# A change to a kernel

A Trainium2 kernel in raw Bass. Each change is traced through the code before it is run; then its result is given, and at the end why.

## The inputs

From the reference program:

~~~python
kernel_name = 'mk_early_fusion_d2_tok_img256_r4_790b95'
~~~

The reference program's inputs, by name, type and shape:

~~~text
x: float32 [4, 1, 1024, 64]
txt: float32 [4, 77, 64]
L0_tok_d_gamma_batched: float32 [1024, 1024]
L0_tok_Wq: float32 [64, 64]
L0_tok_bq: float32 [64]
L0_tok_Wk: float32 [64, 64]
L0_tok_bk: float32 [64]
L0_tok_Wv: float32 [64, 64]
L0_tok_bv: float32 [64]
L0_tok_Wo: float32 [64, 64]
L0_tok_bo: float32 [64]
L0_tok_prelu_a: float32 []
L0_attn_Wf: float32 [64, 512]
L0_attn_Uf: float32 [128, 512]
L0_attn_bf: float32 [512]
L0_attn_Wb: float32 [64, 512]
L0_attn_Ub: float32 [128, 512]
L0_attn_bb: float32 [512]
L0_attn_Wd: float32 [256, 512]
L0_attn_Ud: float32 [128, 512]
L0_attn_bd: float32 [512]
L0_attn_Wo: float32 [128, 64]
L0_attn_bo: float32 [64]
L0_ffn_Wr: float32 [64, 64]
L0_ffn_br: float32 [64]
L0_ffn_W1: float32 [64, 64, 128]
L0_ffn_b1: float32 [64, 128]
L0_ffn_W2: float32 [64, 128, 64]
L0_ffn_b2: float32 [64, 64]
L1_attn_W: float32 [64, 64]
L1_attn_a: float32 [128, 1]
L1_ffn_attention_mask: float32 [8, 1, 1, 1024]
L1_ffn_wr: float32 [64, 1]
L1_ffn_br: float32 [1]
L1_ffn_w1: float32 [64, 256]
L1_ffn_b1: float32 [256]
L1_ffn_w2: float32 [256, 64]
L1_ffn_b2: float32 [64]
~~~

## The kernel

This version passes the check below. Parts that the changes do not touch are left out, as marked.

~~~python
from contextlib import ExitStack
import concourse.bass as bass
import concourse.mybir as mybir
F32 = mybir.dt.float32
BF16 = mybir.dt.bfloat16
F16 = mybir.dt.float16
U32 = mybir.dt.uint32
I32 = mybir.dt.int32
ACT = mybir.ActivationFunctionType
ALU = mybir.AluOpType
AX = mybir.AxisListType
P = 128
B = 4
T_IMG = 1024
T_TXT = 77
T = T_IMG + T_TXT
D = 64
T_TILES = -(-T // P)
T_PAD = T_TILES * P
IMG_TILES = T_IMG // P
# ... lines 21 to 23 left out
BANK = 512
EPS = 1e-5
H = 128
GATES = 4
GROUP = 4
# ... lines 29 to 31 left out
FRONT = BODY
# ... lines 33 to 38 left out
        self.eng, self.sem, self.n = eng, sem, 0
# ... lines 40 to 43 left out
def setup_constants(nc, sb, c):
# ... lines 45 to 49 left out
    with nc.semaphore("zeroed") as zeroed, nc.semaphore("selected") as selected, nc.Block() as block:
        @block.gpsimd
        def _(pool):
            pool.memset(c["ident"][:, :], 0.0).then_inc(zeroed, 1)
            pool.memset(c["ident_bf"][:, :], 0.0).then_inc(zeroed, 1)
            pool.memset(c["R"][:, :, :, :], 0.0)
            pool.memset(c["ones_row"][:, :], 1.0)
            pool.wait_ge(zeroed, 2)
            for m in (c["ident"], c["ident_bf"]):
                pool.affine_select(out=m[:, :], in_=m[:, :], compare_op=ALU.not_equal, fill=1.0,
                                   base=0, pattern=[[-1, P]], channel_multiplier=1).then_inc(selected, 1)
def token_mixer(nc, a, c):
    ctx = ExitStack()
    with ctx:
        def sb(name, shape, dt=F32):
            return ctx.enter_context(nc.sbuf_tensor(name, shape, dt))
        def sem(name):
            return ctx.enter_context(nc.semaphore(name))
        HALVES = T_IMG // BANK
        R, ident, ones_row = c["R"], c["ident"], c["ones_row"]
        gamma = sb("gamma", [P, IMG_TILES, T_IMG])
        gammaT = sb("gammaT", [P, IMG_TILES, T_IMG])
        x = sb("x_rows", [P, B, IMG_TILES, D])
        xT = sb("x_cols", [D, 2, T_IMG])
        qT = sb("qT", [D, 2, T_IMG])
        kT = sb("kT", [D, 2, T_IMG])
# ... lines 76 to 78 left out
        y = sb("y_rows", [P, IMG_TILES * D])
        neg = sb("y_neg", [P, IMG_TILES * D])
        w = {n: sb("tok_" + n, [D, D]) for n in ("Wq", "Wk", "Wv", "Wo")}
        bq, bk = sb("tok_bq", [D, 1]), sb("tok_bk", [D, 1])
        bv, bo = sb("tok_bv", [P, D]), sb("tok_bo", [P, D])
        slope = sb("tok_slope", [P, 1])
        ps_a = ctx.enter_context(nc.psum_tensor("tok_a", [P, HALVES, BANK], F32))
        ps_b = ctx.enter_context(nc.psum_tensor("tok_b", [P, HALVES, BANK], F32))
        ps_ret = ctx.enter_context(nc.psum_tensor("tok_ret", [D, HALVES, BANK], F32))
# ... lines 88 to 94 stand in the diff
        ret_filled, ret_emptied = sem("ret_filled"), sem("ret_emptied")
# ... lines 96 to 104 stand in the diff
            sp.dma_start(x[:, :, :, :].rearrange("p b k d -> p (b k) d"),
                         a["x"].rearrange("b o (k p) d -> p (b o k) d", p=P)).then_inc(loaded_x, 16)
            for n in w:
                sp.dma_start(w[n][:, :], a["L0_tok_" + n]).then_inc(loaded_w, 16)
            sp.dma_start(bq[:, :], a["L0_tok_bq"].rearrange("(d o) -> d o", o=1)).then_inc(loaded_w, 16)
            sp.dma_start(bk[:, :], a["L0_tok_bk"].rearrange("(d o) -> d o", o=1)).then_inc(loaded_w, 16)
            sp.dma_start(bv[:, :], a["L0_tok_bv"].partition_broadcast(P)).then_inc(loaded_w, 16)
# ... lines 112 to 148 stand in the diff
                                             start=True, stop=True)
                        return last
                    fill(turn(b, i), project)
                if b:
                    pe.wait_ge(v_emptied, b)
                for k in range(IMG_TILES):
# ... lines 155 to 166 stand in the diff
                    last.then_inc(applied, 1)
                    return last
                for s in range(IMG_TILES):
                    def scores(ps):
                        for h in range(HALVES):
# ... lines 172 to 178 stand in the diff
                pe.wait_ge(ret_emptied, b + 1)
                if b:
                    pe.wait_ge(y_done, b)
                for k in range(IMG_TILES):
                    last = pe.matmul(ps_y[:, k * D:(k + 1) * D], retT[:, k * P:(k + 1) * P], w["Wo"][:, :],
                                     start=True, stop=True, skip_group_check=True)
# ... lines 185 to 205 stand in the diff
        @block.vector
        def _(dve):
            chain = Link(dve, link)
            dve.wait_ge(loaded_w, 16 * 10)
            for b in range(B):
                dve.wait_ge(v_filled, b + 1)
# ... lines 212 to 218 stand in the diff
                    dve.tensor_tensor(scaled[:, s % 2, :], pair[n % 2][:, :, :].rearrange("p h n -> p (h n)"),
                                      gammaT[:, s, :], ALU.mult).then_inc(emptied, 1)
                dve.wait_ge(y_filled, b + 1)
                chain(dve.tensor_tensor(y[:, :].rearrange("p (k d) -> p k d", d=D),
                                        ps_y[:, :].rearrange("p (k d) -> p k d", d=D),
                                        bo[:, None, :].to_broadcast([P, IMG_TILES, D]), ALU.add))
                chain(dve.tensor_scalar(neg[:, :], y[:, :], 0.0, slope[:, :], ALU.min, ALU.mult))
                dve.scalar_tensor_tensor(R[:, b, 0:IMG_TILES, :].rearrange("p k d -> p (k d)"), y[:, :], 0.0,
                                         neg[:, :], ALU.max, ALU.add).then_inc(y_done, 1)
                dve.wait_ge(y_done, b + 1)
def layer_norm(nc, c, tag):
    ctx = ExitStack()
    with ctx:
        def sb(name, shape, dt=F32):
            return ctx.enter_context(nc.sbuf_tensor(name + tag, shape, dt))
        def sem(name):
            return ctx.enter_context(nc.semaphore(name + tag))
        R, XN, XT, ident = c["R"], c["XN"], c["XT"], c["ident"]
        rows = R[:, :, :, :].rearrange("p b k d -> p (b k) d")
# ... lines 238 to 242 left out
        ps = [ctx.enter_context(nc.psum_tensor(f"ln{i}{tag}", [P, BANK], F32)) for i in range(2)]
        link, var_done, root_done = sem("ln_link"), sem("var_done"), sem("root_done")
        normed, turned, moved = sem("normed"), sem("turned"), sem("moved")
        block = ctx.enter_context(nc.Block())
# ... lines 247 to 278 left out
        def _(act):
            act.wait_ge(var_done, 1)
            act.activation(root[:, :], var[:, :], ACT.Sqrt).then_inc(root_done, 1)
            for n in range(TURNS):
                act.wait_ge(turned, n + 1)
                act.activation(XT[:, n * TURN * P:(n + 1) * TURN * P], ps[n % 2][:, :], ACT.Copy).then_inc(moved, 1)
            act.wait_ge(moved, TURNS)
def split_weight(dve, chain, parts, src, scratch, small=None):
# ... lines 287 to 295 left out
class Stream:
    def __init__(self, nc, ctx, tag, reverse):
        def sb(name, shape, dt=F32):
            return ctx.enter_context(nc.sbuf_tensor(name + tag, shape, dt))
        def sem(name):
            return ctx.enter_context(nc.semaphore(name + tag))
# ... lines 302 to 323 left out
    def slot(self, k):
# ... lines 325 to 402 left out
def lstm(nc, a, c):
    ctx = ExitStack()
    with ctx:
        def sb(name, shape, dt=F32, ctx=ctx):
            return ctx.enter_context(nc.sbuf_tensor(name, shape, dt))
        R, XT = c["R"], c["XT"]
        COLS = FRONT + T_PAD
# ... lines 410 to 415 left out
        with ExitStack() as fin:
            def sem(name):
                return fin.enter_context(nc.semaphore(name))
# ... lines 419 to 421 left out
            ps = [fin.enter_context(nc.psum_tensor(f"dec_out{i}", [P, BANK], F32)) for i in range(2)]
            loaded, scaled, filled, added, link = sem("lo"), sem("sc"), sem("fi"), sem("ad"), sem("li")
            block = fin.enter_context(nc.Block())
            rows = R[:, :, :, :].rearrange("p b k d -> p (b k) d")
            columns = hist[:, :, :].rearrange("p b t -> p (b t)")
            @block.sync
            def _(sp):
                sp.dma_start(w_out[:, :], a["L0_attn_Wo"]).then_inc(loaded, 16)
                sp.dma_start(b_out[:, :], a["L0_attn_bo"].partition_broadcast(P)).then_inc(loaded, 16)
            @block.tensor
            def _(pe):
                pe.wait_ge(scaled, 1)
                for n in range(TURNS):
                    if n >= 2:
                        pe.wait_ge(added, n - 1)
# ... lines 437 to 440 left out
                    last.then_inc(filled, 1)
            @block.vector
            def _(dve):
# ... lines 444 to 447 left out
                for n in range(TURNS):
                    m = min(TURN, N_TILES - n * TURN)
                    part = rows[:, n * TURN:n * TURN + m, :]
                    dve.wait_ge(filled, n + 1)
                    dve.tensor_tensor(part, part, ps[n % 2][:, 0:m * D].rearrange("p (k d) -> p k d", d=D), ALU.add)\
                       .then_inc(added, 1)
                dve.wait_ge(added, TURNS)
def encoder(nc, a, c, ctx, h_last, COLS):
    def sb(name, shape, dt=F32, ctx=ctx):
        return ctx.enter_context(nc.sbuf_tensor(name, shape, dt))
# ... lines 458 to 463 left out
    bias = [sb(f"bias{d}", [P, GATES * H], BF16) for d in range(2)]
    pick = sb("pick", [P, GROUP * B], BF16)
    with ExitStack() as prep:
# ... lines 467 to 471 left out
        loaded, link = (prep.enter_context(nc.semaphore(n)) for n in ("enc_loaded", "enc_link"))
        block = prep.enter_context(nc.Block())
        @block.sync
        def _(sp):
            for d, (wn, un, bn) in enumerate(names):
                sp.dma_start(u_raw[d][:, :], a[un]).then_inc(loaded, 16)
                for h in range(2):
                    sp.dma_start(w_raw[d][h * D:(h + 1) * D, :], a[wn]).then_inc(loaded, 16)
                sp.dma_start(b_raw[d][:, :], a[bn].partition_broadcast(P)).then_inc(loaded, 16)
        @block.vector
        def _(dve):
# ... lines 483 to 500 left out
            for d in range(2):
# ... lines 502 to 512 left out
                chain(dve.tensor_copy(bias[d][0:32, :], b_raw[d][0:32, :]))
                chain(dve.tensor_copy(bias[d][32:64, :], b_raw[d][32:64, :]))
                chain(dve.tensor_copy(bias[d][64:96, :], b_raw[d][64:96, :]))
                for q in (1, 2):
                    rows = slice(32 * q, 32 * q + 32)
                    for _ in range(q):
                        chain(dve.tensor_tensor(b_raw[d][rows, :], b_raw[d][rows, :], bias[d][rows, :], ALU.subtract))
                        chain(dve.tensor_copy(bias[d][rows, :], b_raw[d][rows, :]))
    streams = [Stream(nc, ctx, "_fwd", False), Stream(nc, ctx, "_bwd", True)]
    block = ctx.enter_context(nc.Block())
    @block.tensor
    def _(pe):
        def seed(d, group, first_t, gates):
            s = streams[d]
            base = FRONT + first_t if d == 0 else FRONT + T - GROUP - first_t
            out_ifg = s.z_ifg[group % 2][:, 0:GROUP * 3 * B].rearrange("p (t n) -> p t n", t=GROUP)
            out_o = s.z_o[group % 2][:, 0:GROUP * B].rearrange("p (t n) -> p t n", t=GROUP)
            moving = [x[:, :, bass.ds(base, GROUP)].rearrange("p b t -> p t b") for x in (x12, x31)]
            for g in gates:
                out = out_ifg[:, :, g * B:(g + 1) * B] if g < 3 else out_o
                for i, m in enumerate((moving[0], moving[0], moving[1])):
# ... lines 534 to 545 left out
    def _(act):
        act.wait_ge(streams[0].tanh_done, 1)
        act.activation(h_last[:, 0, :], streams[0].tanh_c[:, :], ACT.Tanh)
        def step(t, k, j):
            for s in streams:
                s.act_step(act, t, k)
        time_loop(act, step)
# ... lines 553 to 576 left out
def decoder(nc, a, c, ctx, h_last, hist):
    def sb(name, shape, dt=F32):
        return ctx.enter_context(nc.sbuf_tensor(name, shape, dt))
    def sem(name):
        return ctx.enter_context(nc.semaphore(name))
# ... lines 582 to 584 left out
    with ExitStack() as prep:
        def psb(name, shape, dt=F32):
            return prep.enter_context(nc.sbuf_tensor(name, shape, dt))
# ... lines 588 to 594 left out
        ps = prep.enter_context(nc.psum_tensor("z_ps", [P, BANK], F32))
        loaded, link, scaled, made = (prep.enter_context(nc.semaphore(n)) for n in ("d_ld", "d_lk", "d_sc", "d_mk"))
        block = prep.enter_context(nc.Block())
        @block.sync
        def _(sp):
            sp.dma_start(u_raw[:, :], a["L0_attn_Ud"]).then_inc(loaded, 16)
            sp.dma_start(w_raw[:, :, :], a["L0_attn_Wd"].rearrange("(k p) n -> p k n", p=H)).then_inc(loaded, 16)
            with nc.allow_non_contiguous_dma(reason="512 biases, once"):
                sp.dma_start(b_raw[:, :], a["L0_attn_bd"].rearrange("(g p) -> p g", p=H)).then_inc(loaded, 16)
        @block.tensor
        def _(pe):
            pe.wait_ge(scaled, 1)
            for g in range(GATES):
                for k in range(2):
                    last = pe.matmul(ps[:, g * B:(g + 1) * B], w_raw[:, k, g * H:(g + 1) * H], h_last[:, k, :],
                                     start=(k == 0), stop=(k == 1), skip_group_check=True)
            last.then_inc(made, 1)
        @block.vector
        def _(dve):
# ... lines 614 to 628 left out
            chain(dve.tensor_tensor(z_full[:, :].rearrange("p (g b) -> p g b", b=B),
                                    ps[:, 0:GATES * B].rearrange("p (g b) -> p g b", b=B),
                                    b_raw[:, :, None].to_broadcast([H, GATES, B]), ALU.add))
            split_weight(dve, chain, [t[:, :] for t in z], z_full[:, :], z_rest[:, :])
    s = Stream(nc, ctx, "_dec", False)
    kept = sem("kept")
    block = ctx.enter_context(nc.Block())
    def full(t, k):
        return recent[:, k // GROUP % 2, :, k % GROUP]
    @block.tensor
    def _(pe):
        def seed(group, which=(0, 1)):
            out_ifg = s.z_ifg[group % 2][:, 0:GROUP * 3 * B].rearrange("p (t n) -> p t n", t=GROUP)
            out_o = s.z_o[group % 2][:, 0:GROUP * B].rearrange("p (t n) -> p t n", t=GROUP)
            both = ((out_ifg, slice(0, 3 * B)), (out_o, slice(3 * B, 4 * B)))
            for out, cols in [both[w] for w in which]:
                for i in range(3):
                    m = z[i][:, None, cols].to_broadcast([H, GROUP, cols.stop - cols.start])
# ... lines 647 to 654 left out
    def _(act):
        act.wait_ge(s.tanh_done, 1)
        act.activation(s.h_full[:, :], s.tanh_c[:, :], ACT.Tanh)
        time_loop(act, lambda t, k, j: s.act_step(act, t, k))
# ... lines 659 to 673 left out
    def _(pool):
        for half in range(2):
            pool.memset(hist[:, 2 * half:2 * half + 2, T:], 0.0).then_inc(kept, 1)
        def keep(j, group, n):
            first = j * BODY + group * GROUP
            pool.wait_ge(s.full_done, first + n + 1)
            pool.tensor_copy(hist[:, :, bass.ds(first, n)], recent[:, group % 2, :, 0:n]).then_inc(kept, 1)
# ... lines 681 to 685 left out
E = 64
HID = 128
PAIRS = 2 * B * T
EXPERT_TILES = (PAIRS + E * (P - 1)) // P
BATCH = 4
BATCHES = 2 * -(-EXPERT_TILES // (2 * BATCH))
SLOT_TILES = BATCHES * BATCH
SLOTS = SLOT_TILES * P
SCRATCH_TILES = SLOT_TILES + 1
LEVELS = -(-(B * T) // P)
def scratch_arrays(nc, c):
    c["slots"] = [nc.dram_tensor(f"slots{k}", (SCRATCH_TILES * P, D), F32).ap() for k in range(2)]
    c["answers"] = nc.dram_tensor("answers", (SCRATCH_TILES * P, D), F32).ap()
def clear_scratch(eng, c, zeros, cleared):
    n = 0
    width = zeros.shape[1]
    for m in c["slots"]:
        flat = m.rearrange("(p k) d -> p (k d)", p=P)
        for at in range(0, SCRATCH_TILES * D, width):
            w = min(width, SCRATCH_TILES * D - at)
            eng.dma_start(flat[:, at:at + w], zeros[:, 0:w]).then_inc(cleared, 16)
            n += 1
    eng.dma_start(c["answers"][SLOTS:, :], zeros[:, 0:D]).then_inc(cleared, 16)
    return n + 1
def experts(nc, a, c):
    ctx = ExitStack()
    with ctx:
        def sb(name, shape, dt=F32, ctx=ctx):
            return ctx.enter_context(nc.sbuf_tensor(name, shape, dt))
        slot = sb("slot", [P, 2, N_TILES], U32)
        gate = sb("gate", [P, 2, N_TILES])
        combine = sb("combine", [P, N_TILES, E])
        owner = sb("owner", [1, SLOT_TILES], I32)
        route(nc, a, c, slot, gate, combine, owner)
        w1 = sb("w1_all", [D + 1, E, HID])
        w2 = sb("w2_all", [HID, E, D])
        scatter_rows(nc, a, c, slot, combine, w1, w2)
        run_experts(nc, c, owner, w1, w2)
        gather_answers(nc, c, slot, gate)
def route(nc, a, c, slot, gate, combine, owner):
    ctx = ExitStack()
    with ctx:
        def sb(name, shape, dt=F32):
            return ctx.enter_context(nc.sbuf_tensor(name, shape, dt))
        def sem(name):
            return ctx.enter_context(nc.semaphore(name))
# ... lines 732 to 742 left out
        before = sb("before", [P, P], BF16)
# ... lines 744 to 759 left out
        ps = [ctx.enter_context(nc.psum_tensor(f"route{i}", [P, BANK], F32)) for i in range(2)]
        loaded, built, filled, read = sem("r_loaded"), sem("r_built"), sem("r_filled"), sem("r_read")
        masks, link, exp_in, exp_out, sent = sem("masks"), sem("r_link"), sem("exp_in"), sem("exp_out"), sem("sent")
        block = ctx.enter_context(nc.Block())
# ... lines 764 to 766 left out
        def _(sp):
            sp.dma_start(wr[:, :], a["L0_ffn_Wr"]).then_inc(loaded, 16)
            sp.dma_start(br[:, :], a["L0_ffn_br"].partition_broadcast(P)).then_inc(loaded, 16)
            sp.wait_ge(sent, 1)
            with nc.allow_non_contiguous_dma(reason="one number per slot tile, once"):
                sp.dma_start(owner[0:1, 0:P], own_i[:, 0:1]).then_inc(loaded, 16)
                sp.dma_start(owner[0:1, P:SLOT_TILES], own_i[0:SLOT_TILES - P, 1:2]).then_inc(loaded, 16)
            sp.wait_ge(loaded, 64)
# ... lines 775 to 787 left out
        def _(pe):
            pe.wait_ge(loaded, 32)
            for n in range(TURNS):
# ... lines 791 to 796 left out
                last.then_inc(filled, 1)
            pe.wait_ge(masks, 1)
            for m in range(2 * TURNS):
# ... lines 800 to 802 left out
                pe.matmul(ps[(TURNS + m) % 2][:, 0:rhs.shape[1]], (before if m % 2 else ones)[:, :], rhs,
                          start=True, stop=True).then_inc(filled, 1)
        @block.scalar
        def _(act):
            act.wait_ge(exp_in, 1)
            act.activation(g2, g2, ACT.Exp).then_inc(exp_out, 1)
        @block.vector
        def _(dve):
# ... lines 811 to 817 left out
            for n in range(TURNS):
                k = len(range(N_TILES)[tiles(n)])
                dve.wait_ge(filled, n + 1)
# ... lines 821 to 845 left out
            for m in range(2 * TURNS):
                n = m // 2
                k = len(range(N_TILES)[tiles(n)])
                dve.wait_ge(filled, TURNS + m + 1)
                dve.tensor_copy((place if m % 2 else total)[:, tiles(n), :],
                                ps[(TURNS + m) % 2][:, 0:k * E].rearrange("p (k e) -> p k e", e=E)).then_inc(read, 1)
# ... lines 852 to 879 left out
            for k in range(2):
                chain(dve.tensor_tensor(room[:, :, :], place[:, :, :], hot[k][:, :, :], ALU.mult))
                chain(dve.tensor_reduce(slot_f[:, k, :], room[:, :, :], AX.X, ALU.add))
                rim = slot_f[:, k, T_TILES - 1::T_TILES]
                chain(dve.tensor_scalar(rim, rim, spare[:, :], None, ALU.add))
            chain(dve.tensor_copy(slot[:, :, :], slot_f[:, :, :]))
def scatter_rows(nc, a, c, slot, combine, w1, w2):
    ctx = ExitStack()
    with ctx:
        def sb(name, shape, dt=F32):
            return ctx.enter_context(nc.sbuf_tensor(name, shape, dt))
        def sem(name):
            return ctx.enter_context(nc.semaphore(name))
        rows = c["R"][:, :, :, :].rearrange("p b k d -> p (b k) d")
        XN, ident = c["XN"], c["ident"]
        b2 = sb("b2_all", [E, D])
        mixT = sb("mixT", [E, 2, BATCH * P])
        TURNS = N_TILES // BATCH
        psT = [ctx.enter_context(nc.psum_tensor(f"mixT{i}", [P, BANK], F32)) for i in range(2)]
        psO = [ctx.enter_context(nc.psum_tensor(f"mixO{i}", [P, BANK], F32)) for i in range(2)]
        loaded, weights = sem("s_loaded"), sem("s_weights")
        turned, moved, filled, added = sem("s_turned"), sem("s_moved"), sem("s_filled"), sem("s_added")
        done = [sem(f"scattered{k}") for k in range(2)]
        block = ctx.enter_context(nc.Block())
        @block.sync
        def _(sp):
            sp.dma_start(b2[:, :], a["L0_ffn_b2"]).then_inc(loaded, 16)
            sp.dma_start(w1[0:D, :, :], a["L0_ffn_W1"].rearrange("e d h -> d e h")).then_inc(weights, 16)
            sp.dma_start(w1[D:D + 1, :, :], a["L0_ffn_b1"].rearrange("(o e) h -> o e h", o=1)).then_inc(weights, 16)
            sp.dma_start(w2[:, :, :], a["L0_ffn_W2"].rearrange("e h d -> h e d")).then_inc(weights, 16)
            sp.wait_ge(weights, 48)
        @block.gpsimd
        def _(pool):
            for i in range(N_TILES):
                for k in range(2):
                    if i:
                        pool.wait_ge(done[k], 16 * i)
                    pool.indirect_dma_start(c["slots"][k], bass.IndirectOffsetOnAxis(ap=slot[:, k, i:i + 1], axis=0),
# ... lines 918 to 921 left out
        def _(pe):
            def turn(n):
                if n >= 2:
                    pe.wait_ge(moved, n - 1)
                for j in range(BATCH):
                    last = pe.transpose(psT[n % 2][0:E, j * P:(j + 1) * P], combine[:, n * BATCH + j, :], ident[:, :])
                last.then_inc(turned, 1)
            pe.wait_ge(loaded, 16)
            turn(0)
            for n in range(TURNS):
                if n + 1 < TURNS:
                    turn(n + 1)
                pe.wait_ge(moved, n + 1)
                if n >= 2:
                    pe.wait_ge(added, n - 1)
                for j in range(BATCH):
                    last = pe.matmul(psO[n % 2][:, j * D:(j + 1) * D], mixT[:, n % 2, j * P:(j + 1) * P], b2[:, :],
                                     start=True, stop=True, skip_group_check=True)
                last.then_inc(filled, 1)
        @block.scalar
        def _(act):
            for n in range(TURNS):
                act.wait_ge(turned, n + 1)
                if n >= 2:
                    act.wait_ge(filled, n - 1)
                act.activation(mixT[:, n % 2, :], psT[n % 2][0:E, :], ACT.Copy).then_inc(moved, 1)
        @block.vector
        def _(dve):
            for n in range(TURNS):
                part = rows[:, n * BATCH:(n + 1) * BATCH, :]
                dve.wait_ge(filled, n + 1)
                dve.tensor_tensor(part, part, psO[n % 2][:, 0:BATCH * D].rearrange("p (k d) -> p k d", d=D), ALU.add)\
                   .then_inc(added, 1)
            dve.wait_ge(added, TURNS)
def run_experts(nc, c, owner, w1, w2):
    ctx = ExitStack()
    with ctx:
        def sb(name, shape, dt=F32):
            return ctx.enter_context(nc.sbuf_tensor(name, shape, dt))
        def sem(name):
            return ctx.enter_context(nc.semaphore(name))
        ident = c["ident"]
        raw = [sb(f"raw{k}", [P, 2, BATCH, D]) for k in range(2)]
        rows = sb("slot_rows", [P, 2, BATCH, P])
        cols = sb("slot_cols", [D + 1, 2, BATCH * P])
        w1_now = sb("w1_now", [D + 1, 2, BATCH, HID])
        hid = sb("hid", [HID, 2, BATCH * P])
        res = sb("res", [P, 2, BATCH, D])
# ... lines 970 to 972 left out
        loaded = [sem(f"x_loaded{i}") for i in range(2)]
        added = sem("x_added")
# ... lines 975 to 977 left out
        hid_filled = sem("x_hid")
# ... lines 979 to 983 left out
        dst = c["answers"][0:SLOTS, :].rearrange("(n k p) d -> p n k d", p=P, k=BATCH)
        block = ctx.enter_context(nc.Block())
        def early(n):
            return isinstance(n, int) and n < 2
        def pipeline(eng, *parts):
            def turn(m, h):
                for lag, step in parts:
                    shift, half = divmod(h - lag, 2)
                    n = 2 * (m + shift) + half
                    if not isinstance(n, int) or 0 <= n < BATCHES:
                        step(n, half, m + shift)
# ... lines 995 to 1003 left out
        def _(sp):
            def load(n, h, m):
                if not early(n):
                    sp.wait_ge(added, n)
                for k in range(2):
                    sp.dma_start(raw[k][:, h, :, :], src[k][:, bass.ds(n, 1), :, :][:, 0, :, :])\
                      .then_inc(loaded[h], 16)
            pipeline(sp, (0, load))
        @block.vector
        def _(dve):
            def add(n, h, m):
# ... lines 1015 to 1017 left out
                dve.tensor_tensor(rows[:, h, :, 0:D], raw[0][:, h, :, :], raw[1][:, h, :, :], ALU.add).then_inc(added, 1)
            def relu(n, h, m):
                dve.wait_ge(hid_filled, n + 1)
# ... lines 1021 to 1036 stand in the diff
                pe.wait_ge(added, n + 2)
                if not early(n):
                    pe.wait_ge(moved, n - 1)
                for j in range(BATCH):
                    last = pe.transpose(psX[h][:, j * P:(j + 1) * P], rows[:, h, j, :], ident[:, :])
                last.then_inc(turned, 1)
            def hidden(n, h, m):
# ... lines 1044 to 1048 left out
                last.then_inc(hid_filled, 1)
# ... lines 1050 to 1060 left out
        def _(act):
            def move(n, h, m):
                act.wait_ge(turned, n + 1)
                if not early(n):
                    act.wait_ge(hid_filled, n - 1)
                act.activation(cols[0:D, h, :], psX[h][0:D, :], ACT.Copy).then_inc(moved, 1)
# ... lines 1067 to 1078 left out
def gather_answers(nc, c, slot, gate):
    ctx = ExitStack()
    with ctx:
        rows = c["R"][:, :, :, :].rearrange("p b k d -> p (b k) d")
# ... lines 1083 to 1085 left out
        fetched = [ctx.enter_context(nc.semaphore(f"fetched{i}")) for i in range(CHUNKS)]
        link = ctx.enter_context(nc.semaphore("g_link"))
        block = ctx.enter_context(nc.Block())
        @block.gpsimd
        def _(pool):
            for i in range(N_TILES):
                for k in range(2):
                    pool.indirect_dma_start(got[:, k, i, :], None, c["answers"],
                                            bass.IndirectOffsetOnAxis(ap=slot[:, k, i:i + 1], axis=0))\
                        .then_inc(fetched[i // PER], 16)
# ... lines 1096 to 1108 left out
def graph_attention(nc, a, c):
    ctx = ExitStack()
    with ctx:
        def sb(name, shape, dt=F32):
            return ctx.enter_context(nc.sbuf_tensor(name, shape, dt))
        def sem(name):
            return ctx.enter_context(nc.semaphore(name))
        XT, ident = c["XT"], c["ident"]
        rows = c["R"][:, :, :, :].rearrange("p b k d -> p (b k) d")
# ... lines 1118 to 1127 left out
        tmp = sb("ga_tmp", [P, T])
# ... lines 1129 to 1137 left out
        wide = ctx.enter_context(nc.psum_tensor("ga_wide", [P, len(CH), BANK], F32))
        ps = [ctx.enter_context(nc.psum_tensor(f"ga_ps{i}", [P, BANK], F32)) for i in range(2)]
        loaded, link = sem("ga_loaded"), sem("ga_link")
        filled, read = sem("ga_filled"), sem("ga_read")
# ... lines 1142 to 1145 left out
        block = ctx.enter_context(nc.Block())
        HT = 7
        H_TURNS = -(-N_TILES // HT)
# ... lines 1149 to 1153 left out
        def _(sp):
            sp.dma_start(w[:, 0:D], a["L1_attn_W"]).then_inc(loaded, 16)
            for i in range(2):
                sp.dma_start(av[:, i:i + 1], a["L1_attn_a"][i * D:(i + 1) * D, :]).then_inc(loaded, 16)
        @block.tensor
        def _(pe):
            pe.wait_ge(loaded, 48)
            pe.transpose(ps[0][0:D, 0:D], w[:, 0:D], ident[0:D, 0:D]).then_inc(filled, 1)
# ... lines 1162 to 1183 left out
            turn = 2 + H_TURNS
# ... lines 1185 to 1230 left out
        def _(dve):
# ... lines 1232 to 1261 left out
            turn = 2 + H_TURNS
# ... lines 1263 to 1278 left out
            for b in range(B):
# ... lines 1280 to 1288 left out
                turn = finish(b, turn)
FFN = 4 * D
KEPT = int(0.5 * T) - 1
def depths(nc, a, c):
    ctx = ExitStack()
    with ctx:
        def sb(name, shape, dt=F32):
            return ctx.enter_context(nc.sbuf_tensor(name, shape, dt))
        def sem(name):
            return ctx.enter_context(nc.semaphore(name))
        XT, XN, ident = c["XT"], c["XN"], c["ident"]
        rows = c["R"][:, :, :, :].rearrange("p b k d -> p (b k) d")
        HALVES = FFN // P
        wr, br = sb("md_wr", [D, 1]), sb("md_br", [P, 1])
        wr_rep = sb("md_rep", [D, P])
        w1, b1 = sb("md_w1", [D, FFN]), sb("md_b1", [P, HALVES])
        w2, b2 = sb("md_w2", [P, HALVES, D]), sb("md_b2", [P, D])
# ... lines 1306 to 1318 left out
        ps = [ctx.enter_context(nc.psum_tensor(f"md_ps{i}", [P, BANK], F32)) for i in range(2)]
# ... lines 1320 to 1322 left out
        loaded, link, built = sem("md_loaded"), sem("md_link"), sem("md_built")
        rep_done, filled, read = sem("md_rep_s"), sem("md_filled"), sem("md_read")
        cols_done, cleared = sem("md_cols"), sem("md_cleared")
        h_filled, h_read, y_filled, y_read = sem("md_hf"), sem("md_hr"), sem("md_yf"), sem("md_yr")
        block = ctx.enter_context(nc.Block())
        @block.sync
        def _(sp):
            sp.dma_start(wr[:, :], a["L1_ffn_wr"]).then_inc(loaded, 16)
            sp.dma_start(br[:, :], a["L1_ffn_br"].partition_broadcast(P)).then_inc(loaded, 16)
            sp.dma_start(w1[:, :], a["L1_ffn_w1"]).then_inc(loaded, 16)
            sp.dma_start(w2[:, :, :], a["L1_ffn_w2"].rearrange("(k p) d -> p k d", p=P)).then_inc(loaded, 16)
            sp.dma_start(b2[:, :], a["L1_ffn_b2"].partition_broadcast(P)).then_inc(loaded, 16)
            with nc.allow_non_contiguous_dma(reason="256 biases, once"):
                sp.dma_start(b1[:, :], a["L1_ffn_b1"].rearrange("(k p) -> p k", p=P)).then_inc(loaded, 16)
        @block.gpsimd
        def _(pool):
            for m in (earlier, later):
                pool.memset(m[:, :], 1.0).then_inc(built, 1)
            pool.wait_ge(built, 2)
            for m, s in ((earlier, 1), (later, -1)):
                pool.affine_select(out=m[:, :], in_=m[:, :], compare_op=ALU.is_gt, fill=0.0, base=0,
                                   pattern=[[-s, P]], channel_multiplier=s).then_inc(built, 1)
        @block.tensor
        def _(pe):
            pe.wait_ge(rep_done, 1)
            for n, (s, e) in enumerate(CH):
                if n >= 2:
                    pe.wait_ge(read, n - 1)
                pe.matmul(ps[n % 2][:, 0:e - s], wr_rep[:, :], XT[0:D, s:e], start=True, stop=True).then_inc(filled, 1)
            pe.wait_ge(read, len(CH))
            flat = wide[:, :, :].rearrange("p b t -> p (b t)")
# ... lines 1354 to 1374 left out
        def _(act):
            act.wait_ge(loaded, 16 * 6)
            flat = wide[:, :, :].rearrange("p b t -> p (b t)")
            for n, (s, e) in enumerate(CH):
                act.wait_ge(filled, n + 1)
                act.activation(flat[:, s:e], ps[n % 2][:, 0:e - s], ACT.Identity, bias=br[:, :]).then_inc(read, 1)
# ... lines 1381 to 1387 left out
        def _(dve):
# ... lines 1389 to 1414 left out
            for n in range(Y_TURNS):
# ... lines 1416 to 1418 left out
                dve.tensor_tensor(y[:, sl, :], psY[n % 2][:, 0:m * D].rearrange("p (k d) -> p k d", d=D),
                                  b2[:, None, :].to_broadcast([P, m, D]), ALU.add).then_inc(y_read, 1)
# ... lines 1421 to 1423 left out
_INS = ['x', 'txt', 'L0_tok_d_gamma_batched', 'L0_tok_Wq', 'L0_tok_bq', 'L0_tok_Wk', 'L0_tok_bk', 'L0_tok_Wv',
        'L0_tok_bv', 'L0_tok_Wo', 'L0_tok_bo', 'L0_tok_prelu_a', 'L0_attn_Wf', 'L0_attn_Uf', 'L0_attn_bf',
        'L0_attn_Wb', 'L0_attn_Ub', 'L0_attn_bb', 'L0_attn_Wd', 'L0_attn_Ud', 'L0_attn_bd', 'L0_attn_Wo',
        'L0_attn_bo', 'L0_ffn_Wr', 'L0_ffn_br', 'L0_ffn_W1', 'L0_ffn_b1', 'L0_ffn_W2', 'L0_ffn_b2', 'L1_attn_W',
        'L1_attn_a', 'L1_ffn_wr', 'L1_ffn_br', 'L1_ffn_w1', 'L1_ffn_b1', 'L1_ffn_w2', 'L1_ffn_b2']
def program(nc, a, out, stages=99, start=None):
    with ExitStack() as ctx:
        def sb(name, shape, dt=F32):
            return ctx.enter_context(nc.sbuf_tensor(name, shape, dt))
        c = {}
        setup_constants(nc, sb, c)
        c["XN"] = sb("XN", [P, N_TILES, 2, D])
        scratch_arrays(nc, c)
        with ExitStack() as tmp:
            zeros = tmp.enter_context(nc.sbuf_tensor("zeros", [P, 2048], F32))
            zd = tmp.enter_context(nc.semaphore("zd")); cleared = tmp.enter_context(nc.semaphore("cleared"))
            with nc.Block() as block:
                @block.vector
                def _(dve):
                    dve.memset(zeros[:, :], 0.0).then_inc(zd, 1)
                @block.sync
                def _(sp):
                    sp.wait_ge(zd, 1)
                    n = clear_scratch(sp, c, zeros, cleared)
                    sp.wait_ge(cleared, 16 * n)
        run = [lambda: token_mixer(nc, a, c), lambda: (layer_norm(nc, c, "_1"), lstm(nc, a, c))]
        run += [lambda: (layer_norm(nc, c, "_2"), experts(nc, a, c)), lambda: (layer_norm(nc, c, "_3"), graph_attention(nc, a, c)),
                lambda: (layer_norm(nc, c, "_4"), depths(nc, a, c))]
        for i, f in enumerate(run[:stages]):
            if start is None or i > start[0]:
                f()
            elif i == start[0]:
                load_rows(nc, start[1], c)
        store(nc, c, out)
def load_rows(nc, src, c):
    with nc.semaphore("ldr") as done, nc.Block() as block:
        @block.sync
        def _(sp):
            for b in range(B):
                sp.dma_start(c["R"][:, b, 0:IMG_TILES, :], src[b, 0:T_IMG, :].rearrange("(k p) d -> p k d", p=P)).then_inc(done, 16)
                sp.dma_start(c["R"][0:LAST_ROWS, b, T_TILES - 1, :], src[b, T_IMG:T, :]).then_inc(done, 16)
            sp.wait_ge(done, 16 * 2 * B)
def store(nc, c, out):
    with nc.semaphore("stored") as stored, nc.Block() as block:
        @block.sync
        def _(sp):
            for b in range(B):
                sp.dma_start(out[b, 0:T_IMG, :].rearrange("(k p) d -> p k d", p=P), c["R"][:, b, 0:IMG_TILES, :])\
                  .then_inc(stored, 16)
                sp.dma_start(out[b, T_IMG:T, :], c["R"][0:LAST_ROWS, b, T_TILES - 1, :]).then_inc(stored, 16)
            sp.wait_ge(stored, 16 * 2 * B)
# ... lines 1475 to 1490 left out
~~~

## The check

Each version is built for the chip and then run in the instruction-level simulator with its race detector on. The run must end, and the outputs must be finite and agree with the reference within bounds. A version can fail by a data race, a semaphore race, a deadlock, NaN or inf, wrong values, a read of memory that it has not written, or a refusal by the build. The simulator fills memory that was never written with NaN and refuses most reads of bytes that still belong to an earlier tile. The race detector takes semaphore waits and drains, with what follows from them, as order. Queue order serves between TensorE's matmuls and transposes, except in the row-tile case below; on another engine it does not order a compute instruction's write after an earlier compute instruction's read, whatever the distance. It also counts as data races, when nothing orders them, two engines on one PSUM bank and 32-partition quadrant, reads included; two matmuls from different row tiles of one tiling mode into one bank and quadrant; and two Pool instructions in which different Q7 cores both read or both write the same 16 partitions, the cores being counted from each operand's start partition. A wait on an engine's compute instruction covers its earlier compute instructions. Most reads of SBUF or PSUM bytes last written under another tensor's name are refused, padding included.

## Change 1, to the kernel above

~~~diff
--- before.py
+++ after.py
@@ -88,7 +88,8 @@
         ps_v = ctx.enter_context(nc.psum_tensor("tok_v", [P, BANK], F32))
         ps_y = ctx.enter_context(nc.psum_tensor("tok_y", [P, BANK], F32))
         pair = (ps_a, ps_b)
-        loaded_x, loaded_w, loaded_g = sem("loaded_x"), sem("loaded_w"), sem("loaded_g")
+        loaded_x, loaded_w = sem("loaded_x"), sem("loaded_w")
+        loaded_g = [sem(f"loaded_g{k}") for k in range(IMG_TILES)]
         filled = sem("filled")
         emptied = sem("emptied")
         v_filled, v_emptied = sem("v_filled"), sem("v_emptied")
@@ -96,9 +97,12 @@
         y_filled, y_done = sem("y_filled"), sem("y_done")
         applied = sem("applied")
         link = sem("tok_link")
-        PER_B = 3 + IMG_TILES
+        COLS, Q, K, SCORES = 0, 1, 2, 3
+        PER_B = SCORES + IMG_TILES
         def turn(b, i):
-            return IMG_TILES + b * PER_B + i
+            return i + b * PER_B + (IMG_TILES if b or i >= SCORES else 0)
+        def gamma_turn(k):
+            return SCORES + k
         block = ctx.enter_context(nc.Block())
         @block.sync
         def _(sp):
@@ -112,37 +116,32 @@
             sp.dma_start(bo[:, :], a["L0_tok_bo"].partition_broadcast(P)).then_inc(loaded_w, 16)
             sp.dma_start(slope[:, :], a["L0_tok_prelu_a"].partition_broadcast(P)).then_inc(loaded_w, 16)
             sp.dma_start(R[0:LAST_ROWS, :, T_TILES - 1, :], a["txt"].rearrange("b p d -> p b d")).then_inc(loaded_w, 16)
-            sp.wait_ge(loaded_w, 16 * 10)
-        @block.gpsimd
-        def _(pool):
             g = a["L0_tok_d_gamma_batched"].rearrange("(k p) s -> p k s", p=P)
             for k in range(IMG_TILES):
-                pool.dma_start(gamma[:, k, :], g[:, k, :]).then_inc(loaded_g, 16)
-            pool.wait_ge(loaded_g, 16 * IMG_TILES)
+                sp.dma_start(gamma[:, k, :], g[:, k, :]).then_inc(loaded_g[k], 16)
+            sp.wait_ge(loaded_w, 16 * 10)
         @block.tensor
         def _(pe):
             def fill(n, make):
                 if n >= 2:
                     pe.wait_ge(emptied, n - 1)
                 make(pair[n % 2]).then_inc(filled, 1)
-            pe.wait_ge(loaded_g, 16 * IMG_TILES)
-            for s in range(IMG_TILES):
+            def turn_gamma(k):
                 def gammas(ps):
-                    for k in range(IMG_TILES):
-                        last = pe.transpose(ps[:, k // 4, (k % 4) * P:(k % 4 + 1) * P],
+                    for s in range(IMG_TILES):
+                        last = pe.transpose(ps[:, s // 4, (s % 4) * P:(s % 4 + 1) * P],
                                             gamma[:, k, s * P:(s + 1) * P], ident[:, :])
                     return last
-                fill(s, gammas)
-            pe.wait_ge(loaded_x, 16)
-            pe.wait_ge(loaded_w, 16 * 10)
-            for b in range(B):
+                pe.wait_ge(loaded_g[k], 16)
+                fill(gamma_turn(k), gammas)
+            def project_tokens(b):
                 def columns(ps):
                     for k in range(IMG_TILES):
                         last = pe.transpose(ps[0:D, k // 4, (k % 4) * P:(k % 4 + 1) * P], x[:, b, k, :], ident[:, :])
                     return last
-                fill(turn(b, 0), columns)
-                pe.wait_ge(emptied, turn(b, 0) + 1)
-                for i, n in ((1, "Wq"), (2, "Wk")):
+                fill(turn(b, COLS), columns)
+                pe.wait_ge(emptied, turn(b, COLS) + 1)
+                for i, n in ((Q, "Wq"), (K, "Wk")):
                     def project(ps):
                         for h in range(HALVES):
                             last = pe.matmul(ps[0:D, h, :], w[n][:, :], xT[:, b % 2, h * BANK:(h + 1) * BANK],
@@ -155,12 +154,20 @@
                     last = pe.matmul(ps_v[:, k * D:(k + 1) * D], xT[:, b % 2, k * P:(k + 1) * P], w["Wv"][:, :],
                                      start=True, stop=True, skip_group_check=True)
                 last.then_inc(v_filled, 1)
-                pe.wait_ge(emptied, turn(b, 2) + 1)
+            pe.wait_ge(loaded_x, 16)
+            pe.wait_ge(loaded_w, 16 * 10)
+            project_tokens(0)
+            for k in range(IMG_TILES):
+                turn_gamma(k)
+            for b in range(B):
+                if b:
+                    project_tokens(b)
+                pe.wait_ge(emptied, turn(b, K) + 1)
                 pe.wait_ge(v_emptied, b + 1)
                 if b:
                     pe.wait_ge(ret_emptied, b)
                 def apply(s):
-                    pe.wait_ge(emptied, turn(b, 3 + s) + 1)
+                    pe.wait_ge(emptied, turn(b, SCORES + s) + 1)
                     for h in range(HALVES):
                         last = pe.matmul(ps_ret[:, h, :], v[:, b % 2, s, :], scaled[:, s % 2, h * BANK:(h + 1) * BANK],
                                          start=(s == 0), stop=(s == IMG_TILES - 1))
@@ -172,7 +179,7 @@
                             last = pe.matmul(ps[:, h, :], kT[:, b % 2, s * P:(s + 1) * P],
                                              qT[:, b % 2, h * BANK:(h + 1) * BANK], start=True, stop=True)
                         return last
-                    fill(turn(b, 3 + s), scores)
+                    fill(turn(b, SCORES + s), scores)
                     if s:
                         apply(s - 1)
                 apply(IMG_TILES - 1)
@@ -185,21 +192,25 @@
                 last.then_inc(y_filled, 1)
         @block.scalar
         def _(act):
-            for s in range(IMG_TILES):
-                act.wait_ge(filled, s + 1)
-                act.activation(gammaT[:, s, :], pair[s % 2][:, :, :].rearrange("p h n -> p (h n)"),
-                               ACT.Copy).then_inc(emptied, 1)
+            def flat(n, parts=P):
+                return pair[n % 2][0:parts, :, :].rearrange("p h n -> p (h n)")
+            act.wait_ge(loaded_w, 16 * 10)
             for b in range(B):
                 if b >= 2:
                     act.wait_ge(v_filled, b - 1)
-                act.wait_ge(filled, turn(b, 0) + 1)
-                act.activation(xT[:, b % 2, :], pair[turn(b, 0) % 2][0:D, :, :].rearrange("p h n -> p (h n)"),
-                               ACT.Copy).then_inc(emptied, 1)
-                act.wait_ge(loaded_w, 16 * 10)
-                for i, (dst, bias) in ((1, (qT, bq)), (2, (kT, bk))):
-                    act.wait_ge(filled, turn(b, i) + 1)
-                    act.activation(dst[:, b % 2, :], pair[turn(b, i) % 2][0:D, :, :].rearrange("p h n -> p (h n)"),
-                                   ACT.Identity, bias=bias[:, :]).then_inc(emptied, 1)
+                n = turn(b, COLS)
+                act.wait_ge(filled, n + 1)
+                act.activation(xT[:, b % 2, :], flat(n, D), ACT.Copy).then_inc(emptied, 1)
+                for i, (dst, bias) in ((Q, (qT, bq)), (K, (kT, bk))):
+                    n = turn(b, i)
+                    act.wait_ge(filled, n + 1)
+                    act.activation(dst[:, b % 2, :], flat(n, D), ACT.Identity, bias=bias[:, :]).then_inc(emptied, 1)
+                if b == 0:
+                    for k in range(IMG_TILES):
+                        n = gamma_turn(k)
+                        act.wait_ge(filled, n + 1)
+                        act.activation(gammaT[:, :, k * P:(k + 1) * P],
+                                       flat(n).rearrange("p (s t) -> p s t", t=P), ACT.Copy).then_inc(emptied, 1)
                 act.wait_ge(applied, IMG_TILES * (b + 1))
                 act.activation(retT[:, :], ps_ret[:, :, :].rearrange("p h n -> p (h n)"), ACT.Copy)\
                    .then_inc(ret_emptied, 1)
@@ -212,7 +223,7 @@
                 dve.tensor_tensor(v[:, b % 2, :, :], ps_v[:, :].rearrange("p (k d) -> p k d", d=D),
                                   bv[:, None, :].to_broadcast([P, IMG_TILES, D]), ALU.add).then_inc(v_emptied, 1)
                 for s in range(IMG_TILES):
-                    n = turn(b, 3 + s)
+                    n = turn(b, SCORES + s)
                     dve.wait_ge(filled, n + 1)
                     if IMG_TILES * b + s >= 2:
                         dve.wait_ge(applied, IMG_TILES * b + s - 1)
@@ -1021,16 +1032,19 @@
                 if not early(n):
                     dve.wait_ge(res_filled, n - 1)
                 dve.tensor_scalar(hid[:, h, :], psH[h][:, :], 0.0, None, ALU.max).then_inc(relued, 1)
+            dve.memset(rows[:, :, :, D:], 0.0)
+            dve.memset(cols[D:D + 1, :, :], 1.0).then_inc(added, 1)
+            pipeline(dve, (0, add), (2, relu))
+        @block.gpsimd
+        def _(pool):
             def pick(n, h, m):
                 if not early(n):
-                    dve.wait_ge(hid_filled, n - 1)
+                    pool.wait_ge(hid_filled, n - 1)
                 for j in range(BATCH):
-                    e = dve.value_load(owner[0:1, bass.ds(n * BATCH + j, 1)], min_val=0, max_val=E - 1)
-                    last = dve.tensor_copy(w1_now[:, h, j, :], w1[:, bass.ds(e, 1), :][:, 0, :])
+                    e = pool.value_load(owner[0:1, bass.ds(n * BATCH + j, 1)], min_val=0, max_val=E - 1)
+                    last = pool.tensor_copy(w1_now[:, h, j, :], w1[:, bass.ds(e, 1), :][:, 0, :])
                 last.then_inc(picked, 1)
-            dve.memset(rows[:, :, :, D:], 0.0)
-            dve.memset(cols[D:D + 1, :, :], 1.0).then_inc(added, 1)
-            pipeline(dve, (0, add), (0, pick), (2, relu))
+            pipeline(pool, (0, pick))
         @block.tensor
         def _(pe):
             def columns(n, h, m):
~~~

### Trace

1. The hunks, in the diff's order.
 - Semaphores: `loaded_g` becomes eight semaphores.
 - Numbering: `turn` changes, and `gamma_turn(k) = 3 + k` is new. This affects waits on `filled` and `emptied` and the `pair[n % 2]` choice (two PSUM banks per member).
 - SP block: it now issues the eight gamma loads, and the Pool block is gone.
 - PE: gamma turns are grouped by k instead of s. `project_tokens(0)` runs before them, and later b after.
 - PE waits: `turn(b, 2)` is spelled `turn(b, K)`, and `3 + s` is spelled `SCORES + s`.
 - ACT: Q, K and columns for b=0 come first, then eight gamma copies into `gammaT[:, :, k*P:(k+1)*P]`.
 - DVE: only the spelling of `n`.
 - `run_experts`: `pick` moves from DVE to a Pool block, touching `owner`, `w1`, `w1_now` and `picked`.

2. Numbering by hand. `turn(0,0..2)` = 0, 1, 2. `gamma_turn(0..7)` = 3..10. `turn(0,3)` = 3+8 = 11 and `turn(0,10)` = 18. `turn(1,0)` = 0+11+8 = 19 and `turn(3,10)` = 10+33+8 = 51. The sequence has no gap or repeat, and PE issues fills in exactly this order. `filled` therefore reaches n+1 at turn n.

3. Loads. Could `pe.wait_ge(loaded_g[k], 16)` pass before tile k has landed? Each semaphore carries a single DMA, and the Trainium skill's page on DMA says the full 16 means all the data has landed. `loaded_w` counts four matrices, bq, bk, bv, bo, slope and txt: ten DMAs, so 160, matching `16 * 10`. The gamma loads do not add to it. `loaded_x` still has one DMA. ACT now waits `loaded_w` before its first turn. SP issues those loads without waiting for anybody, so no cycle arises.

4. Gamma layout. For k, s: the transpose of `gamma[:, k, s*P:(s+1)*P]` lands in `ps[:, s // 4, (s % 4)*P:...]`, flat column s*128. The ACT copy views the flat 1024 columns as (s t) and writes `gammaT[:, s, k*128 + t]`. Row p of that block is source column s*128+p, and the free index is source row k*128+t. The former code held the same values: for fixed s, block k at k*128. Input and output are both [128, 8, 128]. Values agree, but each `gammaT[:, s, :]` is complete only after the eighth gamma copy (k=7, turn 10). Formerly row s was complete after copy s.

5. First turns on PE. Fill 0 writes `ps_a`, then `pe.wait_ge(emptied, 1)` covers the xT copy. Fill 1 writes `ps_b`. Fill 2 waits `emptied` 1 and writes `ps_a`, already read by ACT turn 0. V goes to `ps_v`. Fill 3 (gamma 0) waits 2, so `ps_b` has been emptied by turn 1. Fill 6 waits 5, that is turns 0..4; `ps_a` was last emptied by turn 4. Fill 10 waits 9, turns 0..8. Up to here ACT alone increments `emptied`, so each value names one copy. The banks are ordered.

6. Does a wait cover the last gamma copy before the scores? After the eight gamma turns PE meets, for b=0, `pe.wait_ge(emptied, turn(b, K) + 1)`, which is `emptied >= 3`, already true. Next come `v_emptied` 1, and then `fill(turn(0, SCORES))`, n=11, which waits `emptied` 10: ACT turns 0..9. Turn 10, which reads `ps_a` and writes `gammaT[:, :, 896:1024]`, is not covered. Score turn 11 writes `ps_b`, free after turn 9, so the PSUM bank itself is fine.
 In the former order the gammas were turns 0..7 and `turn(0, 2) + 1` was 11, so that wait stood behind all of them.

7. The consumer. DVE for b=0, s=0: `n = turn(0, 3)` = 11, `dve.wait_ge(filled, 12)`. The condition `IMG_TILES * b + s >= 2` is false, so no `applied` wait. Then `tensor_tensor(scaled[:, 0, :], pair[1]..., gammaT[:, 0, :], ALU.mult)` reads all 1024 columns, 896:1024 included.
 Could `filled` 12 imply that ACT turn 10 has finished? `filled` 12 comes from PE, whose newest relevant knowledge is `emptied >= 10`, i.e. turn 9. PE turn 10 finishing only permits ACT turn 10 to start. DVE's earlier waits are `loaded_w` and `v_filled` 1, both from before the gammas. Nothing orders the ACT write of `gammaT[:, 0, 896:1024]` with this DVE read. ACT and DVE are separate engines, ordered only through semaphores. This is a read-after-write race.

8. The same gap reaches `emptied`. Fill 12 waits `emptied` 11, meant to be turn 10's copy out of `ps_a`. The DVE instruction of turn 11 also increments `emptied`, unordered with ACT's turn 10 increment, so either can take the count from 10 to 11. This is a semaphore race, and fill 12 could overwrite `ps_a` under ACT. The ambiguous increment comes when that DVE instruction completes, after its read of `gammaT`. For s=1 on DVE, its `filled` 13 has the ambiguous 11 behind it.

9. Middle and last turns. For b=1, `apply(7)` of b=0 waited `emptied` 19, covering turns 0..18, so fill 19 and ACT's next increments are ordered. Before the b=1 scores, `emptied >= turn(1, 2) + 1` = 22 closes all ACT turns. For b=3 the last wait is 52, a total of 52 increments: 3 + 8 + 8 for b=0 and 11 each for the other three. No hang appears.

10. `pick` on Pool. Operands are `owner`, `w1` and `w1_now`, all SBUF, so the no-PSUM rule is kept. `owner` and `w1` were finished in earlier blocks. Refill of `w1_now[:, h]` for n waits `hid_filled` n-1, meaning batch n-2 on the same half has been read by PE. `picked` is incremented on the last of four copies; all four use the same 65 partitions from partition 0, so each Q7 core writes its own share and completion of the instruction joins the cores. DVE's `add` and `relu` neither read nor write `w1_now`, so they lose no ordering. The `time_loop` part and the PE wait on `picked` are left out.

11. Weighing. The layout, numbering and Pool move hold as printed. The missing order between ACT turn 10 and DVE turn 11 on `gammaT[:, 0, 896:1024]` exists on every schedule as a lack of a semaphore path, even when ACT happens to finish first. It is met in the first block's first score tile. The ambiguous `emptied` count of step 8 follows from the same gap but shows only at that DVE instruction's increment. The forecast is a report of a data race on `gammaT`, with a semaphore race second.

Verdict before the run: it fails with a data race (chance of passing: 4 in 100).

### Result

The version failed with a data race.

~~~text
RaceCondition: Single-core race (core 0)
READ(gammaT) without proper synchronization with prior op WRITE(gammaT) which is Activation instruction #11, but this READ is only synchronized with Activation instructions through #10.
Prior Instruction I-577 : ACT Activation wait:S[filled]>=11 out=[dt.float32@gammaT_set+896:[[8192, 128], [1024, 8], [1, 128]]] in=[dt.float32@tok_a_set:[[1024, 128], [1, 1024]], 0, 1, 0] func=ActivationFunctionType.Copy  update:S[emptied]++1
Current Instruction I-612 : DVE TensorTensor wait:S[filled]>=12 out=[dt.float32@scaled_set:[[2048, 128], [1, 1024]]] in=[dt.float32@tok_b_set:[[1024, 128], [1, 1024]], dt.float32@gammaT_set:[[8192, 128], [1, 1024]]] op=AluOpType.mult  update:S[emptied]++1
~~~

## Trying a fix

Steps 6 to 8 found this fault. I-577 is ACT's copy of gamma turn 10; I-612 is DVE's score turn 11. PE's `turn(b, K) + 1` gives 3 for b=0. It must give 11, which `turn(b, SCORES)` does, closing the count's ambiguity too.

~~~diff
--- before.py
+++ after.py
@@ -163,5 +163,5 @@
                 if b:
                     project_tokens(b)
-                pe.wait_ge(emptied, turn(b, K) + 1)
+                pe.wait_ge(emptied, turn(b, SCORES))
                 pe.wait_ge(v_emptied, b + 1)
                 if b:
~~~

For b=0 PE now waits for 11 before fill 11, so `filled` 12 carries ACT turn 10 to DVE, and DVE's increment follows the count that fill 12 needs. ACT alone supplies those eleven increments, so no cycle arises. For b=1 to 3 the thresholds stay 22, 33 and 44. What remains is a second fault hidden behind the first, most likely in `pick` on Pool, whose partner waits are partly left out. Chance of passing: 88 in 100.

The patched version passed the check.

The run confirms the one-line cure; the patched version was not run on a chip. It keeps all of change 1 and gives up only the overlap of fill 11 with ACT's turn 10. A wait for 11 right after the `turn_gamma` loop would serve as well. The forecast's second fault in `pick` was a guess at left-out waits, and the run shows none. That the semaphore race is gone follows from the code, since no message had reported it.

## Why change 1 failed

The deciding rule is that two engines are ordered only by a semaphore path, and here none joined the last gamma copy to the first product. The Trainium skill's architecture page calls unsynchronised access a real hazard, so a chip could read stale columns. Before the change the gammas were turns 0 to 7, and `pe.wait_ge(emptied, turn(b, 2) + 1)` was 11, behind all eight copies.

The trace in hindsight. The forecast was right. Steps 6 and 7 decided it, naming turn 10, turn 11 and columns 896:1024. The semaphore race of step 8 was not reported by the run that failed. In the patched version DVE's first increment follows `emptied >= 11`, so it can only raise the count to 12, and fill 12 cannot overwrite `ps_a` early. Step 10 left the PE wait on `picked` unseen. The patched version keeps the Pool `pick`, the numbering and the gamma layout of change 1, so its pass shows that they hold under this check.

To carry over. When producer turns move to a later place in a shared turn count, recompute whether some wait on the path to the first reader still covers the last producer. The fill's own wait trails by two turns, so it alone does not cover a producer one turn before the reader. Do so especially where each producer now writes a slice of every row instead of one whole row.
